# A change to a kernel

A Trainium2 kernel in Tile for eight cores. Each change is traced through the code before it is run; then its result is given, and at the end why.

## The inputs

From the reference program:

~~~python
kernel_name = 'mk_hybrid_d1_jaxref_r4_d1583c'
~~~

The reference program's inputs, by name, type and shape, before any split over the cores:

~~~text
L0_attn_a_x: bfloat16 [2, 2048, 256]
L0_attn_a_Wqkv: bfloat16 [256, 768]
L0_attn_a_bqkv: bfloat16 [768]
L0_attn_a_Wout: bfloat16 [256, 256]
L0_attn_a_bout: bfloat16 [256]
L0_attn_a_omega: bfloat16 [2, 16, 16, 32]
L0_attn_a_quad_nodes: bfloat16 [2]
L0_attn_a_quad_weights: bfloat16 [2]
L0_attn_b_Wqkv: bfloat16 [768, 256]
L0_attn_b_bqkv: bfloat16 [768]
L0_attn_b_Wo: bfloat16 [256, 256]
L0_attn_b_bo: bfloat16 [256]
L0_attn_b_wq: bfloat16 [16]
L0_attn_b_wk: bfloat16 [16]
L0_ffn_gate_w: bfloat16 [256, 8]
L0_ffn_w0: bfloat16 [256, 256]
L0_ffn_b0: bfloat16 [256]
L0_ffn_w1: bfloat16 [256, 256]
L0_ffn_b1: bfloat16 [256]
~~~

## The kernel

This version passes the check below.

~~~python
from contextlib import ExitStack, nullcontext
import numpy as np
from concourse import bass, mybir
from concourse.libnrt import PhysicalAddress, get_dma_mask_from_physical
from concourse.kernels.custom_comms.operand import DstId, remote_transfer
BF = mybir.dt.bfloat16
F32 = mybir.dt.float32
I32 = mybir.dt.int32
AF = mybir.ActivationFunctionType
ALU = mybir.AluOpType
AX = mybir.AxisListType
PE, ACT, DVE, POOL = (
    mybir.EngineType.PE,
    mybir.EngineType.Activation,
    mybir.EngineType.DVE,
    mybir.EngineType.Pool,
)
GROUPS = [list(range(8))]
E20 = float(np.exp(20.0))
EM20 = float(np.exp(-20.0))
OUT_BLOCKS = ((0, 1), (2,), (3,))
SAFE = 64.0
def input_shard_spec():
    return {"L0_attn_a_x": ("core_a", ("core_b", "hbm"), None)}
class K:
    def __init__(self, tc, ins, outs):
        self.tc, self.nc, self.ins, self.out = tc, tc.nc, ins, outs[0]
    def t(self, shape, dt, name, tag=None, pool=None):
        return (pool or self.cur).tile(shape, dt, name=name, tag=tag or name)
    def ps(self, shape, dt=F32, which="mm"):
        return self.pools[which].tile(shape, dt, name=which, tag=which)
    def rsqrt(self, out, src, scale=1.0, eps=None):
        nc = self.nc
        nc.scalar.activation(out, src, AF.Ln, scale=scale, bias=0.0 if eps is None else eps)
        self.last_ln = nc.scalar.activation(out, out, AF.Exp, scale=-0.5)
    def stats(self, xs, name):
        nc, n = self.nc, len(xs)
        st = self.t([128, n, 6], F32, name + "_st")
        mv = self.t([128, n, 2], F32, name + "_mv")
        rs = self.t([128, n], F32, name + "_rs")
        for i, x in enumerate(xs):
            nc.vector.bn_stats(st[:, i], x)
            nc.vector.bn_aggr(mv[:, i], st[:, i])
        if self.has_ln:
            self.rsqrt(rs[:], mv[:, :, 1], eps=self.eps5)
        else:
            nc.gpsimd.tensor_scalar(rs[:], mv[:, :, 1], 1e-5, 1.0, ALU.add, ALU.mult)
            nc.gpsimd.tensor_tensor(rs[:], rs[:], self.minus_half, ALU.pow)
        return mv, rs
    def layernorm(self, x, name):
        mv, rs = self.stats([x], name)
        h = self.t([128, 256], BF, name + "_h")
        self.nc.vector.tensor_scalar(h[:], x, mv[:, 0, 0:1], rs[:, 0:1], ALU.subtract, ALU.mult)
        return h
    def transpose_to(self, dst, srcs, copy, which="tr"):
        nc, n = self.nc, len(srcs)
        p = self.ps([128, n, 128], BF, which)
        for i, s in enumerate(srcs):
            nc.tensor.transpose(p[:, i], s, self.ident)
        return copy(dst, p[:])
    def after(self, later, earlier):
        self.tc.add_manual_dep(
            later.ins,
            earlier.ins.name,
            mybir.DependencyInfo(mybir.DependencyClass.NoSync, mybir.DependencyReason.DATA),
            reason="issue order",
        )
    def vcopy(self, dst, src):
        return self.nc.vector.tensor_copy(dst, src)
    def acopy(self, dst, src):
        return self.nc.scalar.copy(dst, src)
    def linear(self, dst, hT, w, key, o=0, res=None):
        nc, n = self.nc, dst.shape[-1]
        if key is not None:
            nc.tensor.matmul(dst, self.row0, self.bias(key, n, o), start=True, stop=False)
        if res is not None:
            nc.tensor.matmul(dst, self.ident, res, start=False, stop=False)
        for k in range(2):
            nc.tensor.matmul(dst, hT[:, k], w[:, k, o : o + n], start=key is None and k == 0, stop=k == 1)
    def exchange3(self, recv, own, sem):
        tc, cc = self.tc, self.cc
        for arm in tc.SwitchCoreId([POOL], n=128):
            p = arm.pa.phys
            tr = []
            for j in (1, 2, 3):
                d = PhysicalAddress.from_phys(p ^ j)
                mask = (0x1F << (5 * (j - 1))) & get_dma_mask_from_physical(p, p ^ j)
                assert mask.bit_count() == 5
                tr.append(
                    remote_transfer(
                        dst_ids=[DstId(rid=d.rid, pnc=d.pnc)],
                        dma_engine_mask=mask,
                        remote_sem=sem.sem,
                        src=own,
                        dst=recv[j - 1],
                    )
                )
            cc.remote_dma_fused(tr)
        cc.wait_inc(sem, 15, acquire=[r for r in recv])
    def setup(self):
        nc, ins = self.nc, self.ins
        t = self.t
        x = ins["L0_attn_a_x"]
        self.xb = t([128, 4, 256], BF, "xb")
        xr = x[:].flatten_outer_dims().rearrange("(t p) d -> p t d", p=128)
        for i in range(4):
            (nc.sync if i % 2 == 0 else nc.scalar).dma_start(self.xb[:, i], xr[:, i])
        self.has_ln = True
        nc.scalar.preload_act_table_set("natural_log_exp_and_others")
        con = t([128, 5], F32, "con", pool=self.sb)
        nc.vector.memset(con[:, 3:4], float(np.log(2.0)))
        nc.vector.memset(con[:, 4:5], -0.5)
        self.ln2, self.minus_half = con[:, 3:4], con[:, 4:5]
        nc.vector.memset(con[:, 0:1], 1e-5)
        nc.vector.memset(con[:, 1:2], 1e-6)
        nc.vector.memset(con[:, 2:3], 1.0)
        self.eps5, self.eps6, self.one = con[:, 0:1], con[:, 1:2], con[:, 2:3]
        self.expo = t([128, 2], F32, "expo")
        nc.vector.memset(self.expo[:, 0:2], 0.5)
        self.rows = t([128, 2560], BF, "rows")
        nc.vector.memset(self.rows[:], 0.0)
        cst = t([128, 384], BF, "cst")
        self.ident, self.tri, self.row0 = cst[:, :128], cst[:, 128:256], cst[:, 256:384]
        nc.gpsimd.memset(cst[:, 0:256], 1.0)
        for dst, op in ((self.ident, ALU.is_equal), (self.tri, ALU.is_ge)):
            nc.gpsimd.affine_select(
                dst, dst, pattern=[[1, 128]], compare_op=op, fill=0.0, base=0, channel_multiplier=-1
            )
        nc.vector.memset(self.row0, 0.0)
        nc.vector.memset(cst[0:1, 256:384], 1.0)
        c = np.zeros((16, 128), np.float32)
        for q in range(128):
            if q % 32 < 16:
                c[q % 16, q] = 1.0
        sel = t([16, 128], BF, "sel")
        self.sel16 = sel[:]
        p = np.arange(128)
        f = np.zeros((128, 4), np.float32)
        f[:, 0] = (p // 16) % 2 == 0
        f[:, 1] = (p // 16) % 2 == 1
        f[:, 2] = (p // 32) % 2 == 0
        f[:, 3] = (p // 32) % 2 == 1
        cf = t([128, 4], F32, "cf")
        rm = np.zeros((8, 128, 3), np.float32)
        for r in range(8):
            for j in (1, 2, 3):
                rm[r, :, j - 1] = ((r % 4) ^ j) < (r % 4)
        self.rmask = t([128, 3], F32, "rmask")
        tab = nc.inline_tensor(rm.reshape(8 * 128, 3), name="rank_tab")
        def wload(name, key, eng, o):
            w = ins[key]
            tl = t([128, 2, w.shape[1]], BF, name)
            eng.dma_start(tl[:], w[:].rearrange("(c p) o -> p c o", p=128))
            return tl
        off = 0
        self.roff = {}
        for key in ("L0_attn_a_bqkv", "L0_attn_a_bout", "L0_ffn_b0", "L0_ffn_b1", "L0_attn_b_bqkv"):
            b = ins[key]
            n = b.shape[0]
            self.roff[key] = off
            if off == 0:
                nc.scalar.dma_start(self.rows[0:1, 0:n], b[:].unsqueeze(0))
            off += n
        self.Wqkv = wload("Wqkv", "L0_attn_a_Wqkv", nc.sync, 768)
        nd = t([128, 2], BF, "nd")
        wt = t([128, 2], BF, "wt")
        nc.sync.dma_start(nd[:], ins["L0_attn_a_quad_nodes"][:].partition_broadcast(128))
        nc.sync.dma_start(wt[:], ins["L0_attn_a_quad_weights"][:].partition_broadcast(128))
        nc.sync.dma_start(cf[:], nc.inline_tensor(f, name="cst_f")[:])
        om = t([128, 2, 2, 32], BF, "om")
        for r in range(2):
            nc.sync.dma_start(
                om[:, :, r], ins["L0_attn_a_omega"][:][r].rearrange("h d m -> (h d) m").rearrange("(c p) m -> p c m", p=128)
            )
        self.Wout = wload("Wout", "L0_attn_a_Wout", nc.sync, 256)
        self.gw = wload("gw", "L0_ffn_gate_w", nc.sync, 8)
        w0 = wload("w0", "L0_ffn_w0", nc.sync, 256)
        w1 = wload("w1", "L0_ffn_w1", nc.sync, 256)
        wb = t([128, 6, 256], BF, "wb")
        nc.sync.dma_start(wb[:], ins["L0_attn_b_Wqkv"][:].rearrange("(c p) i -> p c i", p=128))
        wo = wload("wo", "L0_attn_b_Wo", nc.sync, 256)
        wqc = t([16, 2], BF, "wqc")
        wqr = t([1, 2, 16], BF, "wqr")
        for i, key in enumerate(("L0_attn_b_wq", "L0_attn_b_wk")):
            nc.sync.dma_start(wqr[:, i], ins[key][:].unsqueeze(0))
            nc.sync.dma_start(wqc[:, i : i + 1], ins[key][:].unsqueeze(1))
        for key, o in self.roff.items():
            if o:
                nc.sync.dma_start(self.rows[0:1, o : o + ins[key].shape[0]], ins[key][:].unsqueeze(0))
        nc.gpsimd.dma_start(sel[:], nc.inline_tensor(c, name="cst_sel")[:])
        pid = nc.sync.partition_id()
        nc.sync.dma_start(self.rmask[:], tab[bass.ds(pid * 128, 128), :])
        self.bo = t([128, 256], BF, "bo", pool=self.sb)
        nc.sync.dma_start(self.bo[:], ins["L0_attn_b_bo"][:].partition_broadcast(128))
        self.raw = (nd, wt, cf, om)
        self.raw_w = (w0, w1, wb, wo, wqc, wqr)
    def setup_features(self, earlier):
        nc, t = self.nc, self.t
        nd, wt, cf, om = self.raw
        sq = t([128, 2], F32, "sq")
        sqh = t([128, 2], F32, "sqh")
        first = nc.vector.tensor_scalar(sq[:], nd[:], 0.0, 2.0, ALU.max, ALU.mult)
        self.after(first, earlier)
        nc.gpsimd.tensor_tensor(sqh[:], sq[:], self.expo[:, 0:2], ALU.pow)
        self.OM = t([128, 2, 2, 2, 32], BF, "OM")
        for par in range(2):
            for r in range(2):
                nc.gpsimd.tensor_scalar(
                    self.OM[:, :, par, r], om[:, :, r], sqh[:, r : r + 1], cf[:, par : par + 1], ALU.mult, ALU.mult
                )
        fs = t([128, 4], F32, "fs")
        tmp = t([128, 2], F32, "fs_t")
        for i, src in enumerate((nd, wt)):
            nc.gpsimd.tensor_tensor(tmp[:], src[:], cf[:, 2:4], ALU.mult)
            nc.gpsimd.tensor_tensor(fs[:, i : i + 1], tmp[:, 0:1], tmp[:, 1:2], ALU.add)
        nc.gpsimd.tensor_scalar(fs[:, 2:3], fs[:, 0:1], -1.0, None, ALU.mult)
        nc.gpsimd.tensor_scalar(fs[:, 3:4], fs[:, 1:2], 0.0, 1.0 / 32.0, ALU.max, ALU.mult)
        self.neg_s, self.F = fs[:, 2:3], fs[:, 3:4]
    def setup_pads(self):
        nc, t = self.nc, self.t
        self.Va = t([128, 4, 16, 17], BF, "Va")
        nc.gpsimd.memset(self.Va[:, :, :, 16:17], 1.0)
        self.St = t([128, 4, 8, 34], BF, "St")
        nc.gpsimd.memset(self.St[:], 0.0)
        self.pads = []
        for i in range(4):
            qp = t([128, 32, 32], BF, "b_pad%d" % i)
            nc.gpsimd.memset(qp[:, 0:16, 16:32], 0.0)
            nc.gpsimd.memset(qp[:, 16:32, 16:32], 1.0)
            self.pads.append(qp)
        self.Vp = t([128, 4, 4, 16, 32], BF, "Vp", pool=self.sb)
        for j in range(4):
            nc.gpsimd.memset(self.Vp[:, j, :, :, 16:32], 1.0)
    def setup_weights(self, earlier):
        nc, t = self.nc, self.t
        w0, w1, wb, wo, wqc, wqr = self.raw_w
        self.W01T = t([128, 2, 512], BF, "W01T")
        self.WbT = t([128, 2, 768], BF, "WbT")
        self.WoT = t([128, 2, 256], BF, "WoT")
        self.turns = []
        for k in range(2):
            ks = slice(128 * k, 128 * k + 128)
            self.turns += [
                (
                    self.W01T[:, k].rearrange("p (n q) -> p n q", q=128),
                    [w0[:, 0, ks], w0[:, 1, ks], w1[:, 0, ks], w1[:, 1, ks]],
                    lambda d, s: nc.scalar.mul(d, s, 0.5),
                ),
                (self.WbT[:, k].rearrange("p (n q) -> p n q", q=128), [wb[:, c, ks] for c in range(6)], self.acopy),
                (self.WoT[:, k].rearrange("p (n q) -> p n q", q=128), [wo[:, 0, ks], wo[:, 1, ks]], self.acopy),
            ]
        b0 = self.roff["L0_ffn_b0"]
        halved = nc.vector.tensor_scalar(self.rows[:, b0 : b0 + 512], self.rows[:, b0 : b0 + 512], 0.5, None, ALU.mult)
        self.after(halved, earlier)
        wq = self.ps([128, 2], F32, "ev")
        nc.tensor.matmul(wq[:], self.sel16, wqc[:], start=True, stop=True)
        wqs = t([128, 2], F32, "wqs")
        nc.vector.tensor_copy(wqs[:], wq[:])
        self.wqk = t([128, 1], F32, "wqk")
        nc.gpsimd.tensor_tensor(self.wqk[:], wqs[:, 0:1], wqs[:, 1:2], ALU.mult)
        pr = t([1, 16], F32, "wpr")
        self.after(nc.vector.tensor_tensor(pr[:], wqr[:, 0], wqr[:, 1], ALU.mult), earlier)
        mxw = t([1, 1], F32, "wmx")
        nc.vector.reduce_max(mxw[:], pr[:], axis=AX.X, apply_absolute_value=True)
        self.flag = t([1, 1], I32, "wflag")
        nc.vector.tensor_scalar(self.flag[:], mxw[:], SAFE / 16.0, None, ALU.is_gt)
    def bias(self, key, n=None, o=0):
        off = self.roff[key] + o
        return self.rows[:, off : off + n]
    def sum_squares(self, ss, qk, n, pool):
        nc = self.nc
        sqr = self.t([128, 512], F32, "sqr%d" % n)
        nc.scalar.activation(sqr[:], qk, AF.Square)
        nc.vector.reduce_sum(ss, sqr[:].rearrange("p (h d) -> p h d", d=16), axis=AX.X)
    def stage_a_qkv(self):
        nc, t = self.nc, self.t
        qkT = t([128, 4, 512], BF, "qkT")
        hTs, qks = [], []
        st = t([128, 4, 6], F32, "ln1_st")
        mv = t([128, 4, 2], F32, "ln1_mv")
        for i in range(4):
            nc.vector.bn_stats(st[:, i], self.xb[:, i])
            nc.vector.bn_aggr(mv[:, i], st[:, i])
        rs = t([128, 4], F32, "ln1_rs")
        self.rsqrt(rs[:], mv[:, :, 1], eps=self.eps5)
        for i in range(4):
            h = t([128, 256], BF, "ln1h%d" % i)
            applied = nc.vector.tensor_scalar(
                h[:], self.xb[:, i], mv[:, i, 0:1], rs[:, i : i + 1], ALU.subtract, ALU.mult
            )
            hT = t([128, 2, 128], BF, "a_hT%d" % i)
            self.transpose_to(hT[:], [h[:, 0:128], h[:, 128:256]], self.acopy if i % 2 else self.vcopy)
            hTs.append(hT)
        self.setup_features(applied)
        self.setup_pads()
        for pair in range(2):
            ss = t([128, 2, 32], F32, "a_ss%d" % pair)
            for n in range(2):
                i = 2 * pair + n
                qk = self.ps([128, 512])
                self.linear(qk[:], hTs[i], self.Wqkv, "L0_attn_a_bqkv")
                self.sum_squares(ss[:, n], qk[:], i % 2, i % 2)
                qks.append(qk)
            nc.vector.tensor_scalar(ss[:], ss[:], 1e-24, None, ALU.max)
            rn = t([128, 2, 32], F32, "a_rn%d" % pair)
            self.rsqrt(rn[:], ss[:])
            for n in range(2):
                i = 2 * pair + n
                qn = t([128, 512], BF, "a_qn%d" % i)
                nc.vector.tensor_tensor(
                    qn[:].rearrange("p (h d) -> p h d", d=16),
                    qks[i][:].rearrange("p (h d) -> p h d", d=16),
                    rn[:, n].unsqueeze(2).to_broadcast([128, 32, 16]),
                    ALU.mult,
                )
                self.transpose_to(
                    qkT[:, :, 128 * i : 128 * i + 128],
                    [qn[:, 128 * c : 128 * c + 128] for c in range(4)],
                    self.vcopy if i % 2 else self.acopy,
                )
        cur, self.cur = self.cur, self.sb
        self.setup_weights(applied)
        self.cur = cur
        for i in range(4):
            v = self.ps([128, 256], F32, "ev")
            self.linear(v[:], hTs[i], self.Wqkv, "L0_attn_a_bqkv", 512)
            nc.scalar.copy(self.Va[:, i, :, 0:16], v[:].rearrange("p (h d) -> p h d", d=16))
        self.qkT = qkT
    def stage_a_features(self):
        nc, t, qkT = self.nc, self.t, self.qkT
        self.phiQ = [t([128, 512], BF, "phiQ%d" % p) for p in range(8)]
        self.phiK = [t([128, 512], BF, "phiK%d" % p) for p in range(8)]
        phiKt = t([128, 8, 4, 128], BF, "phiKt")
        def feature(which, p):
            c, j = p // 4, p % 4
            rows = slice(32 * j, 32 * j + 32)
            pr = self.ps([128, 512])
            nc.tensor.matmul(
                pr[:],
                self.OM[rows, c].rearrange("p a r m -> p (a r m)"),
                qkT[rows, 2 * which + c],
                start=True,
                stop=True,
                tile_position=(32 * j, 0),
            )
            e = t([128, 512], BF, "a_e%d" % (p % 4))
            nc.scalar.activation(e[:], pr[:], AF.Exp, bias=self.neg_s)
            if which == 0:
                clip = nc.vector.tensor_scalar(e[:], e[:], E20, EM20, ALU.min, ALU.max)
                eng = nc.gpsimd if p % 2 == 0 else nc.vector
                eng.tensor_scalar(self.phiQ[p][:], e[:], self.F, 1.0, ALU.mult, ALU.mult)
            else:
                nc.vector.tensor_scalar(self.phiK[p][:], e[:], E20, EM20, ALU.min, ALU.max)
                self.transpose_to(
                    phiKt[:, p],
                    [self.phiK[p][:, 128 * i : 128 * i + 128] for i in range(4)],
                    self.acopy if p % 4 == 3 else self.vcopy,
                )
                clip = None
            return clip
        return feature, phiKt
    def stage_a_keys(self):
        self.feature, phiKt = self.stage_a_features()
        for p in range(8):
            self.feature(1, p)
        self.add_prefix = self.states(phiKt)
    def stage_a_queries(self):
        for p in range(8):
            last = self.feature(0, p)
        for i, hh in ((0, 0), (1, 0), (0, 1), (1, 1), (2, 0), (2, 1), (3, 0), (3, 1)):
            for par in range(2):
                self.diagonal(i, hh, par)
            if self.turns and i < 3:
                self.transpose_to(*self.turns.pop(0))
            if (i, hh) == (1, 0):
                self.add_prefix(last)
            if hh == 1 and i > 0:
                self.context(i - 1)
        self.context(3)
    def diagonal(self, i, hh, par):
        nc = self.nc
        tok = slice(128 * i, 128 * i + 128)
        rows = slice(64 * par, 64 * par + 64)
        sp = self.ps([128, 4, 128], F32, "st")
        for q in range(4):
            p = 4 * hh + q
            nc.tensor.matmul(
                sp[:, q],
                self.phiK[p][rows, tok],
                self.phiQ[p][rows, tok],
                start=True,
                stop=True,
                tile_position=(64 * par, 0),
                skip_group_check=True,
            )
        quad = 2 * hh + par
        dst = self.sT[i][:, 4 * quad : 4 * quad + 4]
        if par == 0:
            nc.vector.tensor_tensor(dst, sp[:], self.tri.unsqueeze(1).to_broadcast([128, 4, 128]), ALU.mult)
        else:
            nc.scalar.copy(dst, sp[:])
            nc.gpsimd.affine_select(
                dst, dst, pattern=[[0, 4], [1, 128]], compare_op=ALU.is_ge, fill=0.0, base=0, channel_multiplier=-1
            )
    def context(self, i):
        nc, t = self.nc, self.t
        tok = slice(128 * i, 128 * i + 128)
        cx = self.ps([128, 16, 17], F32, "cx")
        for h in range(16):
            p, par = h // 2, h % 2
            slot = 4 * (2 * (p // 4) + par) + p % 4
            nc.tensor.matmul(cx[:, h], self.sT[i][:, slot], self.Va[:, i, h], start=h == 0, stop=False, skip_group_check=True)
        for p in range(8):
            nc.tensor.matmul(
                cx[:, 2 * p : 2 * p + 2].rearrange("p a d -> p (a d)"),
                self.phiQ[p][:, tok],
                self.St[:, i, p],
                start=False,
                stop=True,
                skip_group_check=True,
            )
        dn = t([128, 16], F32, "a_dn%d" % i)
        nc.vector.tensor_scalar(dn[:], cx[:, :, 16], 1e-6, None, ALU.max)
        nc.vector.reciprocal(dn[:], dn[:])
        z = t([128, 256], BF, "a_z%d" % i)
        nc.vector.tensor_tensor(
            z[:].rearrange("p (h d) -> p h d", d=16),
            cx[:, :, 0:16],
            dn[:].unsqueeze(2).to_broadcast([128, 16, 16]),
            ALU.mult,
        )
        zT = t([128, 2, 128], BF, "a_zT%d" % i)
        self.transpose_to(zT[:], [z[:, 0:128], z[:, 128:256]], self.acopy)
        o = self.ps([128, 256], F32, "o")
        self.linear(o[:], zT, self.Wout, "L0_attn_a_bout", res=self.xb[:, i])
        nc.scalar.copy(self.x1[:, i], o[:])
        return o
    def states(self, phiKt):
        nc, t = self.nc, self.t
        Sc = t([128, 4, 8, 17], F32, "Sc")
        for i in range(4):
            sp = self.ps([128, 8, 34], F32, "ev")
            for p in range(8):
                nc.tensor.matmul(
                    sp[:, p],
                    phiKt[:, p, i],
                    self.Va[:, i, 2 * p : 2 * p + 2].rearrange("p a d -> p (a d)"),
                    start=p == 0,
                    stop=True,
                    skip_group_check=True,
                )
            for par in range(2):
                rows = slice(64 * par, 64 * par + 64)
                dst, src = Sc[rows, i], sp[rows, :, 17 * par : 17 * par + 17]
                if i == 0:
                    nc.vector.tensor_copy(dst, src)
                else:
                    nc.vector.tensor_tensor(dst, src, Sc[rows, i - 1], ALU.add)
        rec = self.rec
        self.exchange3([rec[:, j] for j in range(3)], Sc[:, 3].rearrange("p a d -> p (a d)"), self.cc.sems[0])
        def add_prefix(earlier):
            base = t([128, 136], F32, "st_base")
            first = nc.vector.tensor_scalar(base[:], rec[:, 0], self.rmask[:, 0:1], None, ALU.mult)
            self.after(first, earlier)
            for j in (1, 2):
                nc.vector.scalar_tensor_tensor(base[:], rec[:, j], self.rmask[:, j : j + 1], base[:], ALU.mult, ALU.add)
            b3 = base[:].rearrange("p (a d) -> p a d", d=17)
            for i in range(4):
                for par in range(2):
                    rows = slice(64 * par, 64 * par + 64)
                    dst = self.St[rows, i, :, 17 * par : 17 * par + 17]
                    if i == 0:
                        nc.vector.tensor_copy(dst, b3[rows])
                    else:
                        nc.vector.tensor_tensor(dst, Sc[rows, i - 1], b3[rows], ALU.add)
        return add_prefix
    def ffn_turn(self, h, name, copy):
        hT = self.t([128, 2, 128], BF, name + "_hT")
        self.transpose_to(hT[:], [h[:, 0:128], h[:, 128:256]], copy)
        return hT
    def ffn_in(self, hT, name):
        nc, t = self.nc, self.t
        lg = self.ps([128, 8], F32, "ev")
        for k in range(2):
            nc.tensor.matmul(lg[:], hT[:, k], self.gw[:, k], start=k == 0, stop=k == 1)
        f = self.ps([128, 512])
        self.linear(f[:, 0:256], hT, self.W01T, "L0_ffn_b0")
        yield
        self.linear(f[:, 256:512], hT, self.W01T, "L0_ffn_b0", 256)
        ls = t([128, 8], F32, name + "_ls")
        nc.vector.tensor_scalar(ls[:], lg[:], -1.0, None, ALU.mult)
        mn = t([128, 1], F32, name + "_mn")
        e = t([128, 8], F32, name + "_e")
        sm = t([128, 1], F32, name + "_sm")
        gt = t([128, 8], F32, name + "_gt")
        ct = t([128, 2], F32, name + "_ct")
        g = t([128, 3], F32, name + "_g")
        nc.vector.tensor_reduce(mn[:], ls[:], axis=AX.X, op=ALU.min)
        nc.scalar.activation(e[:], ls[:], AF.Exp, scale=-1.0, bias=mn[:], accum_out=sm[:])
        th = t([128, 512], F32, name + "_th")
        if self.has_ln:
            nc.scalar.activation(th[:], f[:], AF.Exp, scale=-2.0)
            nc.scalar.activation(th[:], th[:], AF.Ln, bias=self.one)
            nc.scalar.activation(th[:], th[:], AF.Exp, scale=-1.0, bias=self.ln2)
        else:
            nc.scalar.activation(th[:], f[:], AF.Tanh)
        nc.vector.tensor_scalar(gt[:], ls[:], ls[:, 1:2], None, ALU.is_lt)
        nc.vector.reduce_sum(ct[:, 0:1], gt[:], axis=AX.X)
        nc.vector.scalar_tensor_tensor(ct[:, 1:2], ls[:, 0:1], ls[:, 1:2], ct[:, 0:1], ALU.is_equal, ALU.add)
        nc.vector.reciprocal(sm[:], sm[:])
        nc.vector.scalar_tensor_tensor(g[:, 0:1], ls[:, 0:1], mn[:], sm[:], ALU.is_le, ALU.mult)
        nc.vector.scalar_tensor_tensor(g[:, 2:3], ct[:, 1:2], 1.0, sm[:], ALU.is_equal, ALU.mult)
        nc.vector.tensor_tensor(g[:, 1:2], g[:, 2:3], e[:, 1:2], ALU.mult)
        yield th, f, g
    def ffn_out(self, x, out, name, state):
        nc, t = self.nc, self.t
        th, f, g = state
        if self.has_ln:
            nc.vector.tensor_tensor(th[:], th[:], f[:], ALU.mult)
        else:
            nc.vector.scalar_tensor_tensor(th[:], th[:], 1.0, f[:], ALU.add, ALU.mult)
        y = t([128, 256], F32, name + "_y")
        nc.vector.scalar_tensor_tensor(y[:], th[:, 0:256], g[:, 0:1], x, ALU.mult, ALU.add)
        nc.vector.scalar_tensor_tensor(out, th[:, 256:512], g[:, 1:2], y[:], ALU.mult, ALU.add)
    def qkv_in(self, i):
        nc, t = self.nc, self.t
        h = self.layernorm(self.x2[:, i], "ln3%d" % i)
        hT = t([128, 2, 128], BF, "b_hT%d" % i)
        self.transpose_to(hT[:], [h[:, 0:128], h[:, 128:256]], self.acopy)
        qk = self.ps([128, 512])
        self.linear(qk[:], hT, self.WbT, "L0_attn_b_bqkv")
        ss = t([128, 32], F32, "b_ss%d" % i)
        self.sum_squares(ss[:], qk[:], i % 2, i % 2)
        v = self.ps([128, 256], F32, "ev")
        self.linear(v[:], hT, self.WbT, "L0_attn_b_bqkv", 512)
        vc = self.Vc[:, 0, i // 2, i % 2]
        nc.scalar.copy(vc, v[:])
        nc.gpsimd.tensor_copy(self.Vp[:, 0, i, :, 0:16], vc.rearrange("p (h d) -> p h d", d=16))
        return qk, ss
    def qkv_out(self, i, state):
        nc, t = self.nc, self.t
        qk, ss = state
        rn = t([128, 32], F32, "b_rn%d" % i)
        with self.tc.high_priority() if i == 3 else nullcontext():
            self.rsqrt(rn[:], ss[:], scale=1.0 / 16.0, eps=self.eps6)
        qp = self.pads[i]
        for h in (slice(16, 32), slice(0, 16)) if i == 3 else (slice(0, 32),):
            nc.vector.tensor_tensor(
                qp[:, h, 0:16],
                qk[:].rearrange("p (h d) -> p h d", d=16)[:, h],
                rn[:, h].unsqueeze(2).to_broadcast([128, h.stop - h.start, 16]),
                ALU.mult,
            )
        flat = qp[:].rearrange("p h d -> p (h d)")
        tk = self.ps([128, 8, 128], BF, "tk")
        for g in (4, 5, 6, 7, 0, 1, 2, 3):
            nc.tensor.transpose(tk[:, g], flat[:, 128 * g : 128 * g + 128], self.ident)
        (self.vcopy if i % 2 else self.acopy)(self.KT[:, 0, i // 2, :, 128 * (i % 2) : 128 * (i % 2) + 128], tk[:, 4:8])
        turned = self.QT[:, :, 128 * i : 128 * i + 128]
        if i == 3:
            nc.vector.tensor_scalar(turned, tk[:, 0:4], self.wqk[:], None, ALU.mult)
        else:
            nc.scalar.activation(turned, tk[:, 0:4], AF.Copy, scale=self.wqk[:])
    def share_kv(self, half):
        self.exchange3([self.KV[:, j, half] for j in (1, 2, 3)], self.KV[:, 0, half], self.cc.sems[1 + half])
    def true_max(self):
        nc, tc, t = self.nc, self.tc, self.t
        rv = nc.values_load(self.flag[0:1, 0:1], min_val=0, max_val=1)
        with tc.If(rv > 0):
            with tc.For_i(0, 512, 128) as tok:
                q = t([128, 4, 128], BF, "m_q")
                nc.vector.tensor_copy(q[:], self.QT[:, :, bass.ds(tok, 128)])
                mxs = t([128, 16, 32], BF, "m_pad")
                nc.vector.memset(mxs[:], 0.0)
                mf = t([128, 16, 4], F32, "m_f")
                for h in range(16):
                    g, j = h // 4, h % 4
                    rows = slice(32 * j, 32 * j + 32)
                    for s in range(4):
                        sp = self.ps([128, 512])
                        nc.tensor.matmul(
                            sp[:].rearrange("p (a n) -> p a n", a=2),
                            q[rows, g],
                            self.KT[rows, s, :, g],
                            start=True,
                            stop=True,
                            tile_position=(32 * j, 0),
                        )
                        nc.vector.reduce_max(mf[:, h, s : s + 1], sp[:], axis=AX.X, negate=True)
                nc.vector.tensor_reduce(mxs[:, :, 16], mf[:], axis=AX.X, op=ALU.min)
                mT = self.ps([128, 4, 128], BF, "tr")
                flat = mxs[:].rearrange("p h d -> p (h d)")
                for g in range(4):
                    nc.tensor.transpose(mT[:, g], flat[:, 128 * g : 128 * g + 128], self.ident)
                nc.vector.tensor_tensor(self.QT[:, :, bass.ds(tok, 128)], q[:], mT[:], ALU.add)
    def attention(self):
        nc, tc, t = self.nc, self.tc, self.t
        half_first = [(1, 0), (2, 0), (3, 0), (1, 1), (2, 1), (3, 1)]
        own = list(range(4))
        theirs = [4 * c + 2 * h + w for c, h in half_first for w in range(2)]
        plan = [(0, own, [(0, 256), (256, 256)]), (1, theirs, [(0, 256), (256, 128), (384, 128)])]
        flat = []
        first, last = set(), {}
        for phase, kbs, blocks in plan:
            for q0, qn in blocks:
                m = 512 // qn
                for gp in range(2):
                    items = [
                        (phase, q0, qn, tuple(kbs[i : i + m]), 2 * gp + gg, j)
                        for i in range(0, len(kbs), m)
                        for gg in range(2)
                        for j in range(4)
                    ]
                    first.update(items[:4])
                    last[items[-1]] = (phase, q0, qn, gp)
                    flat += items
        zb = {}
        self.zs = t([128, 4, 512], BF, "zs")
        zo = t([128, 4, 512], F32, "zo")
        chunks = [flat[i : i + 3] for i in range(0, len(flat), 3)]
        S, P, side, last_score = {}, {}, [], [None]
        def scores(u):
            sp = self.sp.tile([128, 3, 512], F32, name="sc", tag="sc")
            S[u] = sp
            for kk in range(4):
                for b, (phase, q0, qn, kbs, g, j) in enumerate(chunks[u]):
                    if kk >= len(kbs):
                        continue
                    kb = kbs[kk]
                    rows = slice(32 * j, 32 * j + 32)
                    last_score[0] = nc.tensor.matmul(
                        sp[:, b, qn * kk : qn * kk + qn],
                        self.KT[rows, kb // 4, kb % 4 // 2, g, 128 * (kb % 2) : 128 * (kb % 2) + 128],
                        self.QT[rows, g, q0 : q0 + qn],
                        start=True,
                        stop=True,
                        tile_position=(32 * j, 0),
                        skip_group_check=True,
                    )
        def expo(u):
            n = len(chunks[u])
            p = self.pbuf.tile([128, 3, 512], BF, name="pe", tag="pe")
            P[u] = p
            nc.scalar.activation(p[:, 0:n], S[u][:, 0:n], AF.Exp)
        def pv(u):
            p = P[u]
            for kk in range(4):
                for b, it in enumerate(chunks[u]):
                    phase, q0, qn, kbs, g, j = it
                    if kk >= len(kbs):
                        continue
                    key, gg = (phase, q0, g // 2), g % 2
                    if key not in zb:
                        if len(zb) % 2 and len(zb) < 6:
                            zb[key] = self.mi.tile([128, 2, qn], F32, name="zacc2", tag="mi")
                        else:
                            zb[key] = self.zp.tile([128, 2, qn], F32, name="zacc", tag="zacc")
                    kb = kbs[kk]
                    mm = nc.tensor.matmul(
                        zb[key][32 * j : 32 * j + 32, gg],
                        self.Vp[:, kb // 4, kb % 4, 4 * g + j],
                        p[:, b, qn * kk : qn * kk + qn],
                        start=it in first and kk == 0,
                        stop=kk == len(kbs) - 1,
                        tile_position=(0, 32 * j),
                        skip_group_check=True,
                    )
                    if kk == 0 and b == 0:
                        self.after(mm, last_score[0])
            for it in chunks[u]:
                if it not in last:
                    continue
                phase, q0, qn, gp = last[it]
                z = zb[(phase, q0, gp)]
                sums = zo[:, 2 * gp : 2 * gp + 2, q0 : q0 + qn]
                if phase == 0:
                    copied = nc.vector.tensor_copy(sums, z[:])
                    if (q0, gp) == (256, 0):
                        for c in (1, 2, 3):
                            ex = nc.vector.tensor_copy(
                                self.Vp[:, c, :, :, 0:16].rearrange("p (a t) h d -> p a t h d", a=2),
                                self.Vc[:, c].rearrange("p a t (h d) -> p a t h d", d=16),
                            )
                            self.after(ex, copied)
                else:
                    nc.vector.tensor_tensor(self.zs[:, 2 * gp : 2 * gp + 2, q0 : q0 + qn], z[:], sums, ALU.add)
                    if gp == 1 and q0 < 384:
                        side.append(self.epilogue(0 if q0 == 0 else 1))
        for i in range(4):
            nc.gpsimd.tensor_tensor(self.x2[:, i], self.x2[:, i], self.bo[:], ALU.add)
        N = len(chunks)
        scores(0)
        scores(1)
        for u in range(N):
            expo(u)
            if u + 2 < N:
                scores(u + 2)
            if u % 2 == 1 or u == N - 1:
                for w in range(u - u % 2, u + 1):
                    pv(w)
            if side and (u % 2 == 1 or len(side) > 1) and next(side[0], 0) == 0:
                side.pop(0)
        for g in side:
            for _ in g:
                pass
    def epilogue(self, block):
        nc, t = self.nc, self.t
        tiles = OUT_BLOCKS[block]
        x3 = t([128, len(tiles), 256], F32, "x3")
        xo = t([128, len(tiles), 256], BF, "xo%d" % block)
        def one(n, i):
            zt = self.ps([128, 16, 32], BF, "tr")
            for g in range(4):
                nc.tensor.transpose(
                    zt[:, 4 * g : 4 * g + 4].rearrange("p h d -> p (h d)"),
                    self.zs[:, g, 128 * i : 128 * i + 128],
                    self.ident,
                )
            rc = t([128, 16], F32, "e_rc%d" % n)
            nc.vector.reciprocal(rc[:], zt[:, :, 16])
            zn = t([128, 256], BF, "e_zn%d" % n)
            nc.vector.tensor_tensor(
                zn[:].rearrange("p (h d) -> p h d", d=16),
                zt[:, :, 0:16],
                rc[:].unsqueeze(2).to_broadcast([128, 16, 16]),
                ALU.mult,
            )
            yield
            zT = t([128, 2, 128], BF, "e_zT%d" % n)
            self.transpose_to(zT[:], [zn[:, 0:128], zn[:, 128:256]], self.vcopy)
            yield
            o = self.ps([128, 256], F32, "ev")
            self.linear(o[:], zT, self.WoT, None)
            nc.vector.tensor_tensor(x3[:, n], o[:], self.x2[:, i], ALU.add)
            h = self.layernorm(x3[:, n], "f2%d_ln" % i)
            yield
            hT = self.ffn_turn(h, "f2%d" % i, self.vcopy)
            yield
            steps = self.ffn_in(hT, "f2%d" % i)
            next(steps)
            yield
            state = next(steps)
            self.ffn_out(x3[:, n], xo[:, n], "f2%d" % i, state)
        gens = [one(n, i) for n, i in enumerate(tiles)]
        if block < len(OUT_BLOCKS) - 1:
            for g in gens:
                yield from g
                yield
        else:
            while gens:
                gens = [g for g in gens if next(g, 0) is None]
        self.send_out(block, xo)
    def send_out(self, block, xo):
        nc, tc = self.nc, self.tc
        tiles = OUT_BLOCKS[block]
        ev, cc, recv = self.ev[block], self.cc, self.cc.sems[3 + block]
        inc = cc.remote_dma_broadcast_einops(
            ev[:].rearrange("p r t d -> p r (t d)"),
            xo[:].rearrange("p t d -> p (t d)"),
            remote_sem=recv,
            repeat="R p f -> S p R f",
        )
        cc.wait_inc(recv, inc, acquire=[ev[:]])
        dst = self.out[:].flatten_outer_dims().rearrange("(r t p) d -> t p r d", r=8, t=4)
        for n, i in enumerate(tiles):
            nc.sync.dma_start(dst[i], ev[:, :, n])
def kernel(tc, ins, outs):
    k = K(tc, ins, outs)
    with tc.sbuf_pool(name="sb", bufs=1) as sb:
        k.sb = k.cur = sb
        k.KV = k.t([128, 4, 2, 1536], BF, "KV")
        k.KT = k.KV[:, :, :, 0:1024].rearrange("p s a (g n) -> p s a g n", g=4)
        k.Vc = k.KV[:, :, :, 1024:1536].rearrange("p s a (t d) -> p s a t d", t=2)
        k.rec = k.t([128, 3, 136], F32, "st_rec")
        k.ev = [k.t([128, 8, len(b), 256], BF, "ev%d" % n) for n, b in enumerate(OUT_BLOCKS)]
        shared = [k.KV[:, 1:4], k.rec[:]] + [e[:] for e in k.ev]
        with tc.collective(replica_groups=GROUPS, shared_outs=shared, sems=3 + len(OUT_BLOCKS)) as cc:
            k.cc = cc
            with ExitStack() as stack:
                run(k, tc, sb, stack)
def pools(k, tc, stack, **bufs):
    k.pools = {n: stack.enter_context(tc.psum_pool(name=n, bufs=b, reuse_waits="tile")) for n, b in bufs.items()}
def run(k, tc, sb, stack):
    k.x1 = k.t([128, 4, 256], F32, "x1")
    k.x2 = k.t([128, 4, 256], F32, "x2")
    k.QT = k.t([128, 4, 512], BF, "QT")
    k.setup()
    with tc.sbuf_pool(name="sa", bufs=1) as sa:
        k.cur = sa
        k.sT = [k.t([128, 16, 128], BF, "sT%d" % i) for i in range(4)]
        with ExitStack() as st:
            pools(k, tc, st, mm=4, tr=2, ev=2)
            k.stage_a_qkv()
        with ExitStack() as st:
            pools(k, tc, st, mm=3, tr=3, ev=2)
            k.stage_a_keys()
        with ExitStack() as st:
            pools(k, tc, st, st=2, mm=2, cx=2, tr=1, o=1)
            k.stage_a_queries()
        with ExitStack() as st:
            pools(k, tc, st, tr=1, ev=1, mm=4, tk=2)
            ffn, qkv = {}, {}
            for step in range(8):
                if step < 4:
                    name = "f1%d" % step
                    hT = k.ffn_turn(k.layernorm(k.x1[:, step], name + "_ln"), name, k.acopy)
                    *_, ffn[step] = k.ffn_in(hT, name)
                if 0 <= step - 1 < 4:
                    i = step - 1
                    k.ffn_out(k.x1[:, i], k.x2[:, i], "f1%d" % i, ffn[i])
                if 0 <= step - 3 < 4:
                    qkv[step - 3] = k.qkv_in(step - 3)
                if 0 <= step - 4 < 4:
                    k.qkv_out(step - 4, qkv[step - 4])
                if step == 5:
                    k.share_kv(0)
            k.cur = sb
            k.share_kv(1)
            k.has_ln = False
            k.after(tc.nc.scalar.preload_act_table_set("exp_and_others"), k.last_ln)
            k.true_max()
    at = stack.enter_context(tc.sbuf_pool(name="at", bufs=1))
    k.cur = at
    with tc.psum_pool(name="sc", bufs=2, reuse_waits="tile") as sp, tc.psum_pool(
        name="z", bufs=1, reuse_waits="tile"
    ) as zp, tc.psum_pool(name="mi", bufs=1, reuse_waits="tile") as mi, tc.sbuf_pool(name="pb", bufs=4) as pbuf:
        k.sp, k.zp, k.mi, k.pbuf = sp, zp, mi, pbuf
        k.pools = dict.fromkeys(("f", "mm", "tr", "ev"), OneTag(mi))
        k.attention()
    with ExitStack() as st:
        pools(k, tc, st, mm=4, tr=2, ev=2)
        for _ in k.epilogue(len(OUT_BLOCKS) - 1):
            pass
class OneTag:
    def __init__(self, pool):
        self.pool = pool
    def tile(self, shape, dt, name, tag):
        return self.pool.tile(shape, dt, name=name, tag="mi")
~~~

## The check

Each version is built for the chip and then run in the instruction-level simulator with its race detector on. The run must end, and the outputs must be finite and agree with the reference within bounds. A version can fail by a data race, a semaphore race, a deadlock, NaN or inf, wrong values, a read of memory that it has not written, or a refusal by the build. The simulator fills memory that was never written with NaN and refuses most reads of bytes that still belong to an earlier tile. Tile gives a tile its slot at its first write; tiles of one tag take their slots in the order in which the code first writes them, while other ready work may be reordered; a deadlock over slots is found when the kernel is built.

## Change 1, to the kernel above

~~~diff
--- before.py
+++ after.py
@@ -506,11 +506,12 @@
             nc.scalar.activation(th[:], f[:], AF.Tanh)
         nc.vector.tensor_scalar(gt[:], ls[:], ls[:, 1:2], None, ALU.is_lt)
         nc.vector.reduce_sum(ct[:, 0:1], gt[:], axis=AX.X)
-        nc.vector.scalar_tensor_tensor(ct[:, 1:2], ls[:, 0:1], ls[:, 1:2], ct[:, 0:1], ALU.is_equal, ALU.add)
         nc.vector.reciprocal(sm[:], sm[:])
-        nc.vector.scalar_tensor_tensor(g[:, 0:1], ls[:, 0:1], mn[:], sm[:], ALU.is_le, ALU.mult)
-        nc.vector.scalar_tensor_tensor(g[:, 2:3], ct[:, 1:2], 1.0, sm[:], ALU.is_equal, ALU.mult)
-        nc.vector.tensor_tensor(g[:, 1:2], g[:, 2:3], e[:, 1:2], ALU.mult)
+        eng = nc.gpsimd if self.has_ln else nc.vector
+        eng.scalar_tensor_tensor(ct[:, 1:2], ls[:, 0:1], ls[:, 1:2], ct[:, 0:1], ALU.is_equal, ALU.add)
+        eng.scalar_tensor_tensor(g[:, 0:1], ls[:, 0:1], mn[:], sm[:], ALU.is_le, ALU.mult)
+        eng.scalar_tensor_tensor(g[:, 2:3], ct[:, 1:2], 1.0, sm[:], ALU.is_equal, ALU.mult)
+        eng.tensor_tensor(g[:, 1:2], g[:, 2:3], e[:, 1:2], ALU.mult)
         yield th, f, g
     def ffn_out(self, x, out, name, state):
         nc, t = self.nc, self.t
~~~

### Trace

1. There is one hunk, in `ffn_in`. `nc.vector.reciprocal(sm[:], sm[:])` now comes before the `ct[:, 1:2]` line. The three `scalar_tensor_tensor` calls and the final `tensor_tensor` go to `eng`, which is `nc.gpsimd` when `self.has_ln` is true and `nc.vector` otherwise. It touches `ls`, `mn`, `ct`, `sm`, `e` and `g`. No pool, tag, shape, bank or explicit semaphore is altered.

2. When is each engine chosen? `setup` writes `self.has_ln = True`. `run` calls `ffn_in` for steps 0 to 3, names `f10` to `f13`, before `k.has_ln = False`, so those four trips use GpSimd. The epilogue generators run afterwards and use VectorE. The choice is made in Python while tracing, and `eng` is bound before its first use.

3. Does any moved operand lie in PSUM, which GpSimd cannot access (the Trainium skill, "PSUM — Partial Sum Buffer")? The logits are `lg = self.ps([128, 8], F32, "ev")`. The moved lines read `ls`, made by `ls = t([128, 8], F32, ...)` and filled by VectorE from `lg`. `mn`, `e`, `sm`, `gt`, `ct` and `g` also come from `t(...)`, hence from `self.cur`, an SBUF pool. The PSUM tile `f` is read only by the activations and by `ffn_out`. That question closes with the `ls` allocation.

4. Does moving the reciprocal alter a value? The old order was ct1, reciprocal, g0, g2, g1. ct1 reads `ls[:, 0:1]`, `ls[:, 1:2]` and `ct[:, 0:1]`, never `sm`. The two gate lines that read `sm` still follow the reciprocal. The values are the same.

5. Trip f10 by hand. VectorE writes `mn = min(ls)`. ScalarE writes `e = exp(mn - ls)` and `sm`. VectorE writes `gt`, `ct[:, 0:1]` and 1/sm. GpSimd then writes ct1 = (ls0 == ls1) + ct0. Next come g0 = (ls0 <= mn)·(1/sm), g2 = (ct1 == 1)·(1/sm) and g1 = g2·e1. Each column is written before it is read. Trips f11, f12 and f13 differ only in name, and their SBUF tiles carry distinct tags such as `f13_g`, so no SBUF slot is recycled between them.

6. Are the new cross-engine edges ordered? VectorE to GpSimd runs through `ls`, `mn`, `ct0` and `sm`; ScalarE to GpSimd runs through `e`; GpSimd to VectorE runs through `g[:, 0:1]` and `g[:, 1:2]` in `ffn_out`. All are tile accesses outside any critical section, so their semaphores are generated from the access history. No hand-made wait counted the removed VectorE instructions, and the `after` edges name other instructions.

7. GpSimd following itself: g2 reads ct1, and g1 reads g2. Every operand starts at partition 0 and spans 128, so core k reads only partitions 16k to 16k+15, which it wrote itself. The warning about Pool instructions covers reads of another core's partitions, which do not occur here.

8. GpSimd neighbours during steps 0 to 7: the `Vp` copy in `qkv_in` and the exchanges of `share_kv(0)` at step 5 and `share_kv(1)` later. The last gate block belongs to step 3, before step 5. Its inputs depend on `x1`, not on the exchanged `KV` data. No instruction in the gate block waits on the exchanges of `share_kv`, so no cycle arises with them. Contention for the shared port costs time only.

9. Is the instruction itself legal on Pool? The kernel already issues `nc.gpsimd.tensor_scalar` with pointer scalars (`sqh[:, r : r + 1]`, `cf[:, par : par + 1]`) and fp32 `tensor_tensor`. New there are the scalar-tensor-tensor form and the comparisons `is_equal` and `is_le` as arithmetic operations. All operands are fp32, and both pointer scalars and streams are in SBUF. The Trainium skill does not say whether GpSimd accepts this form. The passing calls cover its ingredients but not the form, so a build refusal remains open.

10. Numerics: the comparisons give 0 or 1 and ct1 is a small integer, exact in fp32. `mn` is a minimum over `ls` itself, so `<=` holds at the top entry. The sum of exponentials includes a term of 1, so the reciprocal stays finite. No NaN or drift arises.

11. Weighing: ordering, memory and values all close. The riskiest new access is the VectorE read of `g` in `ffn_out` after GpSimd writes it, closed by the tracked tile `g = t([128, 3], F32, name + "_g")`. The one open fault is a refusal of `eng.scalar_tensor_tensor` on Pool, which would be met first. The printed lines show no rule against it, so the forecast is a pass, held with moderate confidence.

Verdict before the run: it passes the check (chance of passing: 56 in 100).

### Result

The version was refused by the build.

~~~text
ValueError: I-1106: Engine Pool is invalid for TensorScalarPtr instruction. Must be DVE. A scalar_tensor_tensor runs only on the Vector engine (DVE), and the compiler refuses the program. Use nc.vector.scalar_tensor_tensor
~~~

## Trying a fix

Step 9 left this fault open. I-1106 names engine Pool and TensorScalarPtr: the three `eng.scalar_tensor_tensor` lines, reached with `eng = nc.gpsimd`. The third operand is `[128, 1]` each time, so `eng.tensor_scalar` with it as second scalar gives the same values and keeps Pool, unlike `nc.vector`.

~~~diff
--- before.py
+++ after.py
@@ -509,7 +509,7 @@
         nc.vector.reciprocal(sm[:], sm[:])
         eng = nc.gpsimd if self.has_ln else nc.vector
-        eng.scalar_tensor_tensor(ct[:, 1:2], ls[:, 0:1], ls[:, 1:2], ct[:, 0:1], ALU.is_equal, ALU.add)
-        eng.scalar_tensor_tensor(g[:, 0:1], ls[:, 0:1], mn[:], sm[:], ALU.is_le, ALU.mult)
-        eng.scalar_tensor_tensor(g[:, 2:3], ct[:, 1:2], 1.0, sm[:], ALU.is_equal, ALU.mult)
+        eng.tensor_scalar(ct[:, 1:2], ls[:, 0:1], ls[:, 1:2], ct[:, 0:1], ALU.is_equal, ALU.add)
+        eng.tensor_scalar(g[:, 0:1], ls[:, 0:1], mn[:], sm[:], ALU.is_le, ALU.mult)
+        eng.tensor_scalar(g[:, 2:3], ct[:, 1:2], 1.0, sm[:], ALU.is_equal, ALU.mult)
         eng.tensor_tensor(g[:, 1:2], g[:, 2:3], e[:, 1:2], ALU.mult)
         yield th, f, g
~~~

The refused form is gone, and `setup_features` already passes a GpSimd `tensor_scalar` with two pointer scalars. Each output has one column, so a scalar and a stream hold the same value. New are the comparisons on Pool and an immediate before a pointer; a refusal of either could have been hidden by the first. No tile, slot or count changes, so a pass is likely. Chance of passing: 84 in 100.

The patched version passed the check.

The run confirms that the build accepts the three `tensor_scalar` calls on Pool, comparisons and the immediate before a pointer included; the patched version was not run on a chip. The patch cures the fault. All four moved calls stay on GpSimd; only the fused form is given up, on the epilogue's VectorE path too. The forecast's "New are the comparisons on Pool" is too wide: `affine_select` already compared there, and the arithmetic use is new.

## Why change 1 failed

The rule that decides the case is the builder's, given in its message: the fused `scalar_tensor_tensor` form is accepted on the Vector engine alone, whatever its operands hold. Before the change the three calls were written on `nc.vector`, in the epilogue as in the four trips with `self.has_ln` true, and that kept them legal. The fourth moved call, `eng.tensor_tensor`, is not of the refused form.

On a chip. The build refuses this version, so no program exists and nothing reaches a chip.

The trace in hindsight. Step 9 reached the right place and left it open, with the words "so a build refusal remains open". Step 11 then turned "The printed lines show no rule against it" into a forecast of a pass, so missing evidence was counted as permission.

The printed kernel held a hint, though no proof. Every `scalar_tensor_tensor` in it, in `add_prefix`, `ffn_in` and `ffn_out`, is on `nc.vector`, while GpSimd gets `tensor_scalar`, `tensor_tensor`, `tensor_copy`, `memset` and `affine_select`. The rule itself belongs to the builder and had to be known.

Step 9's list of what was new is right: the passing kernel uses `ALU.is_equal` on GpSimd only as the mask comparison of `affine_select`. Its later sentence, that the passing calls cover the form's ingredients, goes too far by that same list, since no GpSimd call there uses a comparison as an arithmetic operation. The patched version passed with `is_equal` and `is_le` used so, which shows that the fused form was the obstacle and the comparisons were not.

Step 2 correctly placed the four Pool trips. Steps 3 to 8 and 10 concern placement, order and values, which the build error does not test. The patched version keeps the same tiles and engines for the moved calls, and its pass agrees with what those steps expected of them.

To carry over. When a change moves instructions to another engine, check each instruction form against what the builder accepts on that engine, `scalar_tensor_tensor` being Vector only by this message. Accepted `tensor_scalar` and `tensor_tensor` calls on GpSimd do not vouch for the fused form.
